# A change to a kernel

A Trainium2 kernel in raw Bass. Each change is traced through the code before it is run; then its result is given, and at the end why.

## The inputs

From the reference program:

~~~python
kernel_name = 'mk_conv_attn_hybrid_d2_conv_nchw512_r4_dbc99f'
~~~

The reference program's inputs, by name, type and shape:

~~~text
x: float32 [16, 128, 28, 28]
L0_conv_dw_w: float32 [128, 1, 3, 3]
L0_conv_dw_b: float32 [128]
L0_conv_bn1_g: float32 [128]
L0_conv_bn1_b: float32 [128]
L0_conv_bn1_m: float32 [128]
L0_conv_bn1_v: float32 [128]
L0_conv_pw_w: float32 [128, 128, 1, 1]
L0_conv_pw_b: float32 [128]
L0_conv_bn2_g: float32 [128]
L0_conv_bn2_b: float32 [128]
L0_conv_bn2_m: float32 [128]
L0_conv_bn2_v: float32 [128]
L1_attn_Wq: float32 [128, 128]
L1_attn_Wk: float32 [128, 128]
L1_attn_Wv: float32 [128, 128]
L1_ffn_Wr: float32 [128, 8]
L1_ffn_W1: float32 [8, 128, 512]
L1_ffn_b1: float32 [8, 512]
L1_ffn_W2: float32 [8, 512, 128]
L1_ffn_b2: float32 [8, 128]
~~~

## The kernel

This version passes the check below. Parts that the changes do not touch are left out, as marked.

~~~python
from contextlib import ExitStack
import concourse.bass as bass
from concourse import mybir
F32 = mybir.dt.float32
F16 = mybir.dt.float16
BF16 = mybir.dt.bfloat16
I32 = mybir.dt.int32
U32 = mybir.dt.uint32
ALU = mybir.AluOpType
ACT = mybir.ActivationFunctionType
AX = mybir.AxisListType
P = 128
IMAGES, SIDE = 16, 28
L = SIDE * SIDE
HALF = L // 2
TOKENS = IMAGES * L
TT, NT = 112, 7
PAD = SIDE + 2
TAPS = 9
PARTS, GROUP_CHANNELS = 4, 32
PLANE = PAD * PAD
EPS = 1e-5
BELOW_QK = 0.25 - 2.0 ** -26
GROUP = 4
DW_THRESH, PW_THRESH = 4.0, 0.001
V_THRESH = 0.3
E, HID = 8, 512
FC = HID // P
WSCALE = 64.0
TILE = 256
REGION = TOKENS + TILE
TILES = (2 * TOKENS + E * (TILE - 1)) // TILE
LEAST_TILES = 2 * TOKENS // TILE
XROWS = E * REGION + (TILES - LEAST_TILES + 1) * TILE
ROW = 2 * P + 6
SKIP = 1.0e6
MAXT = TOKENS // TILE + 1
BANK = 512
DEEP = 4
# ... lines 40 to 46 stand in the diff
SUM_DEEP, SUM_AHEAD = 4, 2
# ... lines 48 to 57 stand in the diff
GELU_HALF = FC // 2
WEIGHTS_AT = {1: (0, 1, 2, 3), 2: (4, 5), 3: (6, 7)}
FIRST_WEIGHTS = 4
HIGH_AT = {2: (0, 1, 2, 3), 3: (4, 5), 4: (6, 7)}
HIGH_OF = {n: k for k, ns in HIGH_AT.items() for n in ns}
LOADS_AT = {0: (0, 1, 2, 3), 1: (4, 5), 2: (6, 7)}
SPARE_AT = 4
CHANNEL_PARAMETERS = ("dw_b", "pw_b", "bn1_g", "bn1_b", "bn1_m", "bn1_v", "bn2_g", "bn2_b", "bn2_m", "bn2_v")
GN = 2 * NT
LOGITS = NT * P
NORMS = 2 * NT + 1
STEPS = IMAGES + 3
OVER_FIRST = (IMAGES * L - 2 * E * HID) // L
assert max(WEIGHTS_AT) < OVER_FIRST + 3 < 10
LOOP_FROM, LOOP_TO = 10, IMAGES - 2
SUM_PARTS = 7
DVE_STEPS = {"x": 4, "norm": 7, "z": 15}
def build(nc, a, out):
    xs16 = nc.dram_tensor("dispatched_rows", (XROWS, ROW), F16, kind="Internal").ap()
    xs = xs16.bitcast(U32)
    ys = nc.dram_tensor("expert_rows", (2 * TOKENS, P), F32, kind="Internal").ap()
    planes = nc.dram_tensor("conv_planes", (2, 2, P, PLANE), F16, kind="Internal").ap()
    x_img = a["x"].rearrange("b c h w -> b c (h w)")
    out_img = out.rearrange("b c h w -> b c (h w)")
    with ExitStack() as ctx:
        def sb(name, shape, dt):
            return ctx.enter_context(nc.sbuf_tensor(name, shape, dt))
        def sem(name):
            return ctx.enter_context(nc.semaphore(name))
        psum = [ctx.enter_context(nc.psum_tensor(f"pair_{n}", [P, 2 * BANK], F32)) for n in "abcd"]
        pa, pb, pc, pd = psum
        ident = sb("ident", [P, P], F32)
        ident16 = sb("ident16", [P, P], F16)
        group_avg = sb("group_avg", [P, P], F32)
        before = sb("before", [P, P], BF16)
        table_warm = sb("table_warm", [P, 1], F32)
        ones = sb("ones", [P, P], BF16)
        causal = sb("causal", [P, TT], BF16)
        w_t = sb("w_t", [P, 4, P], F32)
        chan = sb("chan", [P, 10], F32)
        dw_w = sb("dw_w", [P, PARTS, TAPS], F32)
        dw64 = sb("dw64", [P, PARTS, TAPS], F32)
        dw16 = sb("dw16", [P, PARTS, TAPS], F16)
        same = sb("same", [P, GROUP_CHANNELS], F32)
        bn = sb("bn", [P, 2, 8], F32)
        wr = sb("wr", [P, E], F32)
        wr_c = sb("wr_c", [P, E], F32)
        avg_all = sb("avg_all", [P, P], F32)
        w1 = sb("w1", [P, 2, E * HID], F16)
        w2 = sb("w2", [P, 2, E * HID], F16)
        b2 = sb("b2", [P, E * P], F16)
        b2_tmp = sb("b2_tmp", [1, 2, E * P], F16)
        two_rows = sb("two_rows", [P, P], F16)
        below_qk = sb("below_qk", [P, 1], F32)
        xb_x1 = sb("xb_x1", [P, 4 * L], F32)
        xb = xb_x1[:, 0:2 * L].rearrange("p (u l) -> p u l", u=2)
        x1 = xb_x1[:, 2 * L:4 * L].rearrange("p (u l) -> p u l", u=2)
        pad_words = PLANE + PARTS * PLANE
        conv_y = sb("conv_y", [P, pad_words + 3 * L], F32)
        plane = conv_y[:, 0:PLANE].bitcast(F16).rearrange("p (n c) -> p n c", n=2)
        padx = plane.rearrange("p n (h w) -> p n h w", h=PAD)
        stacked = conv_y[:, PLANE:pad_words].bitcast(F16).rearrange("p (u g c) -> p u g c", u=2, g=PARTS)
        stacked_rows = stacked.rearrange("p u g (h w) -> p u g h w", h=PAD)
        xn64 = conv_y[:, pad_words:pad_words + L]
        h1 = conv_y[:, pad_words + L:pad_words + 2 * L]
        h2 = conv_y[:, pad_words + 2 * L:pad_words + 3 * L]
        gs = sb("gs", [P, 32], F32)
        gst = sb("gst", [P, 12], F32)
        pw_masked = sb("pw_masked", [P, P], F32)
        st = sb("st", [TT, 2 * NT * 6], F32)
        ln = sb("ln", [TT, 5, 2 * NT], F32)
        var = sb("var", [P, NORMS], F32)
        root = sb("root", [P, NORMS], F32)
        newt = sb("newt", [P, 2, NORMS], F32)
        rstd = sb("rstd", [P, NORMS], F32)
        shift = sb("shift", [P, NORMS], F32)
        p1_area = sb("p1_area", [P, FETCHED * 2 * NT * P], F32)
        taken = [0]
        def part(words):
            taken[0] += words
# ... lines 138 to 148 left out
        t2_all = sb("t2_all", [P, IMAGES * L], F32)
        staged = t2_all[:, IMAGES * L - 2 * E * HID:IMAGES * L].rearrange("p (n e h) -> p n e h", n=2, e=E)
# ... lines 151 to 193 left out
        S = {n: sem(n) for n in (
# ... lines 195 to 202 left out
            "t2t_ready", "logit_read", "xn2_ready", "hi_ready", "lo_ready", "chosen_ready", "rank_ready", "rank_read",
# ... lines 204 to 215 left out
        PAIRS = IMAGES // 2
        def some(value):
            return not (isinstance(value, int) and value <= 0)
        class Step:
            def __init__(self, k, j, u, held=False):
                self.k, self.j, self.u, self.held = k, j, u, held
            def image(self, d):
                if isinstance(self.k, int) and not 0 <= self.k - d < IMAGES:
                    return None
                if isinstance(self.k, int) and self.held != (d == 4 and self.k - d >= HELD):
# ... lines 226 to 239 left out
        def weights_of(step):
            return WEIGHTS_AT.get(step.k, ()) if isinstance(step.k, int) else ()
        def table(engine, entries, t, count, most):
            if isinstance(t, int):
# ... lines 244 to 257 left out
        def _(sp):
# ... lines 259 to 303 left out
            def body(step):
# ... lines 305 to 307 left out
                if step.image(3):
                    i, _, u = step.image(3)
                    sp.wait_ge(S["t2_ready"], i + 1)
                    if isinstance(i, int) and i == OVER_FIRST:
                        sp.wait_ge(S["w_lo_ready"], 2 * E)
                    sp.dma_start(t2_all[:, bass.ds(i * L, L)], t2[:, u, :]).then_inc(S[f"t2_kept_{u}"], 16)
                    if not isinstance(i, int) or i + 2 < IMAGES:
# ... lines 315 to 318 left out
                if step.image(0) and (not isinstance(step.k, int) or step.k + 2 < IMAGES):
# ... lines 320 to 325 left out
                if isinstance(step.k, int):
# ... lines 327 to 352 left out
            y_img = ys.rearrange("(b p r) d -> b p (r d)", b=IMAGES, p=TT)
# ... lines 354 to 364 left out
            for t in range(AHEAD, TILES):
                if PADS_AT <= t < PADS_AT + E:
                    place_pad(t - PADS_AT)
# ... lines 368 to 383 left out
            for i in range(EARLY_IMAGES, IMAGES):
                load_y(i)
        @block.gpsimd
        def _(pool):
# ... lines 388 to 474 left out
            for t in range(TILES):
                for i in range(HELD, IMAGES):
                    at = HELD_AT[i - HELD] + 8
# ... lines 478 to 483 left out
        def _(pe):
# ... lines 485 to 517 left out
                    gate(f"stacked_{u}", 64 * j + 64)
                for tap in range(first, end):
                    ky, kx = tap // 3, tap % 3
                    for h in range(2):
                        for g in range(PARTS):
                            last = T.matmul(pa[g * GROUP_CHANNELS:(g + 1) * GROUP_CHANNELS, h * BANK:h * BANK + HALF], tap_w[:, g, tap, :],
                                            stacked_rows[:, u, g, ky + 14 * h:ky + 14 * h + 14, kx:kx + SIDE],
                                            start=(tap == 0), stop=(tap == TAPS - 1), tile_position=(0, g * GROUP_CHANNELS))
                if end == TAPS:
                    last.then_inc(S["conv_ready"], 1)
            def pointwise(step, i):
                if len(weights_of(step)) == 2:
                    pe.wait_ge(S["w_centred"], weights_of(step)[-1] + 1)
                if step.image(4):
                    pe.wait_ge(S["xn2_ready"], i - 2)
                pe.wait_ge(S["pwm_ready"], i + 1)
                pe.wait_ge(S["h1_ready"], i + 1)
                for h in range(2):
                    last = T.matmul(pd[:, h * BANK:h * BANK + HALF], pw_masked[:], h1[:, h * HALF:(h + 1) * HALF], start=True, stop=True)
                last.then_inc(S["pw_ready"], 1)
            def turn_x1(step, i, u):
                if isinstance(i, int) and i == 0:
                    pe.wait_ge(S["w_centred"], FIRST_WEIGHTS)
                if some(i):
                    pe.wait_ge(S["sq_ready"], i)
                pe.wait_ge(S["x1_ready"], i + 1)
                for t in range(NT):
                    last = T.transpose(pb[0:TT, t * P:(t + 1) * P], x1[:, u, t * TT:(t + 1) * TT], ident[:])
                last.then_inc(S["t1_ready"], 1)
            def turn_xn(i):
                pe.wait_ge(S["xn1_ready"], i + 1)
                for t in range(NT):
                    last = T.transpose(pb[:, t * P:t * P + TT], xn[:, t, :], ident[0:TT, 0:TT])
                last.then_inc(S["xnt_ready"], 1)
            def project(pair, w, ready):
                for c0, c1 in ((0, BANK), (BANK, L)):
                    last = T.matmul(pair[:, c0:c1], w_t[:, w, :], xt[:, c0:c1], start=True, stop=True)
                last.then_inc(S[ready], 1)
            def queries(step, i):
                if step.image(4):
                    pe.wait_ge(S["rank_read"], i - 1)
                pe.wait_ge(S["xt_ready"], i + 1)
                project(pb, 0, "q_ready")
            def keys(step, i):
                if step.image(1):
                    pe.wait_ge(S["h1_ready"], i + 2)
                project(pa, 1, "k_ready")
            def values(i):
                if some(i):
                    pe.wait_ge(S["t2_ready"], i)
                pe.wait_ge(S["xt_ready"], i + 1)
                for t in range(NT):
                    last = T.matmul(pc[0:TT, t * P:(t + 1) * P], xt[:, t * TT:(t + 1) * TT], w_t[:, 2, :], start=True, stop=True)
                last.then_inc(S["v_ready"], 1)
            def scores(step, i, ts):
                for t in ts:
                    width = L - t * TT
                    if t == 0:
                        pe.wait_ge(S["sk_ready"], i + 1)
                        pe.wait_ge(S["sq_ready"], i + 1)
                    if t == 1:
                        pe.wait_ge(S["sv_ready"], i + 1)
                        if step.image(0):
                            pe.wait_ge(S["gvar_ready"], i + 4)
                    if 2 <= t < 6:
                        pe.wait_ge(S["seen_ready"], i * NT + t - 1)
                    if t == 6:
                        pe.wait_ge(S["seen_ready"], i * NT + t)
                    for c0 in range(0, width, BANK):
                        c1 = min(c0 + BANK, width)
                        last = T.matmul(score_pair(t)[0:TT, c0:c1], sk[:, t * TT:(t + 1) * TT], sq[:, t * TT + c0:t * TT + c1], start=True, stop=True)
                    last.then_inc(S["score_ready"], 1)
            def attend(i):
                pe.wait_ge(S["tri_ready"], i + 1)
                pe.wait_ge(S["sv_ready"], i + 1)
                for h in range(2):
                    tiles = [t for t in range(NT) if t * TT < (h + 1) * HALF]
                    for t in tiles:
                        l0 = max(t * TT, h * HALF)
                        last = T.matmul(pc[:, h * BANK + l0 - h * HALF:h * BANK + HALF], sv[:, t * P:(t + 1) * P],
                                        seen[:, t * L + l0:t * L + (h + 1) * HALF], start=(t == 0), stop=(t == tiles[-1]))
                last.then_inc(S["att_ready"], 1)
            def turn_t2(i, u):
                pe.wait_ge(S["h2_ready"], min(i + 3, IMAGES) if isinstance(i, int) else i + 3)
                pe.wait_ge(S["t2_ready"], i + 1)
                for t in range(NT):
                    T.transpose(pd[0:TT, t * P:(t + 1) * P], t2[:, u, t * TT:(t + 1) * TT], ident[:])
            def logits(u):
                for t in range(NT):
                    last = T.matmul(pd[0:TT, LOGITS + t * E:LOGITS + (t + 1) * E], t2[:, u, t * TT:(t + 1) * TT], wr_c[:], start=True, stop=True)
                last.then_inc(S["t2t_ready"], 1)
            def rank(i, pair):
                pe.wait_ge(S["chosen_ready"], i + 1)
                T.matmul(pair[:, 0:(NT + 1) * E], before[0:TT, :], chosen[:, :], start=True, stop=False)
                for t in range(NT):
                    n_after = NT - t
                    last = T.matmul(pair[:, (t + 1) * E:(NT + 1) * E].rearrange("p (t e) -> p t e", e=E), ones[0:TT, :],
                                    chosen[:, t * E:(t + 1) * E].rearrange("p (k e) -> p k e", k=1).broadcast_to([TT, n_after, E]),
                                    start=False, stop=(t == NT - 1))
                last.then_inc(S["rank_ready"], 1)
            def body(step):
                norm, cnv, add, att, moe = (step.image(d) for d in range(5))
                if norm:
                    if isinstance(step.k, int) and step.k == 2:
                        pe.wait_ge(S["w_centred"], FIRST_WEIGHTS)
                    group_mean(norm[0])
                if isinstance(step.k, int) and step.k == 0:
                    turn_weights()
                if moe:
                    turn_t2(moe[0], moe[2])
                    logits(moe[2])
                if att:
                    scores(step, att[0], (0, 1))
                if add:
                    turn_x1(step, add[0], add[2])
                if att:
                    scores(step, att[0], (2, 3, 4, 5))
                if cnv:
                    conv(step, *cnv, 0, 2)
                if att:
                    scores(step, att[0], (6,))
                if cnv:
                    conv(step, *cnv, 2, 7)
                if att:
                    attend(att[0])
                if len(weights_of(step)) == 2:
                    weight_means(weights_of(step), step.k)
                if add:
                    turn_xn(add[0])
                if cnv:
                    conv(step, *cnv, 7, 9)
                if len(weights_of(step)) == 4:
                    weight_means(weights_of(step)[:2], step.k)
                if add:
                    values(add[0])
                if moe:
                    rank(moe[0], pb)
                if add:
                    keys(step, add[0])
                if cnv:
                    pointwise(step, cnv[0])
                if len(weights_of(step)) == 4:
                    weight_means(weights_of(step)[2:], step.k)
                if add:
                    queries(step, add[0])
            steps(pe, body)
            def held_t2(i):
                pe.wait_ge(S["h2_ready"], IMAGES)
                pe.wait_ge(S["rank_read"], i)
                pe.wait_ge(S["xn2_ready"], i)
                pe.wait_ge(S["t2_ready"], i + 1)
                for t in range(NT):
                    T.transpose(pa[0:TT, t * P:(t + 1) * P], t2[:, i % 2, t * TT:(t + 1) * TT], ident[:])
                for t in range(NT):
                    last = T.matmul(pa[0:TT, LOGITS + t * E:LOGITS + (t + 1) * E], t2[:, i % 2, t * TT:(t + 1) * TT], wr_c[:], start=True, stop=True)
                last.then_inc(S["t2t_ready"], 1)
            pe.wait_ge(S["tables_early"], 1)
            pe.wait_ge(S["b2_moved"], 32)
            pe.wait_ge(S["w_lo_ready"], 2 * E)
            pe.wait_ge(S["rank_read"], HELD)
            pe.wait_ge(S["xn2_ready"], HELD)
            def hidden(t):
                w0 = experts[t] * HID
                hp, slot = (pb, pc)[t % 2], t % DEEP
                if some(2 * (t - 1)):
                    pe.wait_ge(S["g_ready"], 2 * (t - 1))
# ... lines 684 to 711 left out
            pe.wait_ge(S["t2_ready"], IMAGES)
            hidden(1)
            for t in range(TILES):
                for i in range(HELD, IMAGES):
                    if t == HELD_AT[i - HELD]:
                        held_t2(i)
                    if t == HELD_AT[i - HELD] + 8:
                        pe.wait_ge(S["xn2_ready"], i + 1)
# ... lines 720 to 732 left out
            for i in range(IMAGES):
                turn_sum(i)
        @block.scalar
        def _(act):
# ... lines 737 to 751 left out
            def high_plane(i):
                if some(16 * i):
                    act.wait_ge(S["plane_out"], 16 * i)
                elif isinstance(i, int):
# ... lines 756 to 759 left out
            def first_relu(i):
                if isinstance(i, int) and i == 0:
# ... lines 762 to 795 left out
            def high_rows(i, j, u):
                if some(16 * 2 * NT * j):
                    act.wait_ge(S[f"sent_{u}"], 16 * 2 * NT * j)
                act.wait_ge(S["xn2_ready"], i + 1)
# ... lines 800 to 808 left out
            def body(step):
# ... lines 810 to 825 left out
                if isinstance(step.k, int) and step.k == 0:
# ... lines 827 to 831 left out
                if moe:
                    if some(moe[0]):
                        act.wait_ge(S["lo_ready"], moe[0])
                    norm_rows(xf, pd, NT, range(NT), "xn2_ready", P - 1)
                    high_rows(*moe)
                for n in HIGH_AT.get(step.k, ()) if isinstance(step.k, int) else ():
# ... lines 838 to 868 left out
            for t in range(TILES):
                for i in range(HELD, IMAGES):
                    at = HELD_AT[i - HELD]
# ... lines 872 to 876 left out
                    if at + 4 <= t < at + 8:
                        norm_rows(xf, pa, NT, range(2 * (t - at - 4), min(2 * (t - at - 3), NT)), "xn2_ready", P - 1)
# ... lines 879 to 886 left out
            for i in range(IMAGES):
                act.wait_ge(S["o_ready"], i + 1)
                act.dma_start(out_img[i], o[:, i % SUM_DEEP, :]).then_inc(S[f"out_{i % SUM_DEEP}"], 16)
            for u in range(SUM_DEEP):
                act.wait_ge(S[f"out_{u}"], 16 * IMAGES // SUM_DEEP)
        @block.vector
        def _(dve):
# ... lines 894 to 1085 left out
            def body(step):
                norm, cnv, add, att, moe = (step.image(d) for d in range(5))
                following = step.image(-1) if not isinstance(step.k, int) or step.k + 1 < IMAGES else None
# ... lines 1089 to 1103 left out
                if isinstance(step.k, int) and step.k == 0:
# ... lines 1105 to 1119 left out
                if isinstance(step.k, int) and step.k == 1:
# ... lines 1121 to 1126 left out
                for n in HIGH_AT.get(step.k, ()) if isinstance(step.k, int) else ():
# ... lines 1128 to 1138 left out
                if isinstance(step.k, int) and step.k == EARLY_IMAGES + 3:
                    keep_early()
                if isinstance(step.k, int) and step.k == EARLY_IMAGES + 4:
# ... lines 1142 to 1250 left out
            for t in range(TILES):
                for i in range(HELD, IMAGES):
                    at, step = HELD_AT[i - HELD], held_step(i)
# ... lines 1254 to 1267 left out
                if LATE_TABLES_AT <= t < LATE_TABLES_AT + LATE_PARTS:
                    late_tables(t - LATE_TABLES_AT)
# ... lines 1270 to 1293 left out
            for i in range(IMAGES):
                if i + SUM_AHEAD < IMAGES:
# ... lines 1296 to 1315 left out
~~~

## The check

Each version is built for the chip and then run in the instruction-level simulator with its race detector on. The run must end, and the outputs must be finite and agree with the reference within bounds. A version can fail by a data race, a semaphore race, a deadlock, NaN or inf, wrong values, a read of memory that it has not written, or a refusal by the build. The simulator fills memory that was never written with NaN and refuses most reads of bytes that still belong to an earlier tile.

## Change 1, to the kernel above

~~~diff
--- before.py
+++ after.py
@@ -40,7 +40,7 @@
 EARLY_IMAGES = 13
 EARLY = -(-(2 * EARLY_IMAGES * L - E * (TILE - 1)) // TILE)
 LATE = TILES - EARLY
-HELD = IMAGES - 2
+HELD = IMAGES - 1
 AHEAD = 4
 KNOWN = -(-((2 * EARLY_IMAGES * L + E * (TILE - 1)) // TILE + 1) // DEEP) * DEEP
 FETCHED, ROW_BUFFERS = 6, 8
@@ -48,10 +48,10 @@
 STORE_BATCHES = 4
 TAKE = 16
 STORE_DEEP = STORE_BATCHES * DEEP
-HELD_AT = (0, 12)
-LATE_TABLES_AT = 26
+HELD_AT = (0,)
+LATE_TABLES_AT = 14
 LATE_PARTS = 6
-PADS_AT = 44
+PADS_AT = 30
 SINGLY = 6 * DEEP
 POOL_CONSTS, FIRST_CONSTS = 31, 5
 W_LOADS = 16
~~~

### Trace

1. Hunks in order.
 - `HELD`: 14 to 15. It touches `Step.image(4)`, every `range(HELD, IMAGES)` loop, and PE's two waits `rank_read, HELD` and `xn2_ready, HELD`. Image 14 moves from the held path (`pa`) to the step path (`pd`, `pb`).
 - `HELD_AT`: (0, 12) to (0,). Image 15 is now handled at t=0 instead of 12.
 - `LATE_TABLES_AT`: 26 to 14. `PADS_AT`: 44 to 30.

2. Does a step exist for image 14? `STEPS = IMAGES + 3` = 19, so k runs 0..18. `image(4)` at k=18 gives 14, and `self.held != (d == 4 and 14 >= 15)` is False != False, so the image is returned. k=17 gives 13 as before. k=19, which image 15 would need, does not exist, and image 15 is still held. Every image gets exactly one turn. The dynamic loop ends at `LOOP_TO` = 14, so its highest image(4) is about 10, well under either HELD.

3. Index of `HELD_AT[i - HELD]`: the only i is 15, so the index is 0 and the one-entry tuple suffices. PE calls `held_t2(15)` at t=0 and waits `xn2_ready` 16 at t=8. ACT runs `norm_rows` at t=4..7 over ranges (0,2), (2,4), (4,6), (6,7): all seven tiles.

4. Can `turn_t2(14)` block? It waits `h2_ready` min(17, 16) = 16, reached by image 15's pointwise in step 16. Without the `min` it would wait for 17 and hang; the clamp closes that. `t2_ready` 15 comes from image 14's attention in step 17, whose PE work is already issued. No cycle is visible.

5. Is `pd` free at step 18? Step 17 wrote image 13's transposes and logits there. In ordinary steps `pointwise` waits `xn2_ready, i - 2`: in step 16, i=15 gives 13, covering image 12. Steps 17 and 18 have no cnv (images 16 and 17), so no such wait stands between image 13's pd and `turn_t2(14)`. Previously the next pd writer came after `pe.wait_ge(S["xn2_ready"], HELD)`. This is a real question.

6. Readers of pd for image 13. `rank(13, pb)` waits `chosen_ready` 14, which needs the logits, so that read should be over. The other reader is ACT, `norm_rows(xf, pd, ...)`. In step 17, PE also passes `xn1_ready` 16, `xt_ready` 16 for values and queries, `rank_read` 14 in `queries`, and `tri_ready` 15. At step 18 it needs `t2_ready` 15. If any of these comes from ACT work after its `if moe:` block, or from DVE after its low-plane work, the order is closed. The increments are in omitted lines. No fault is shown, and no close is printed.

7. `pb` at step 18: `rank(14, pb)` waits only `chosen_ready` 15. The last pb content is image 15's queries, and `scores(15)` at t=0 waits `sq_ready` 16 earlier on PE, so the queries were read. Image 13's rank was read by `rank_read` 14 before `queries` in step 17. pb is clean.

8. Do scores touch pd? t=0 waits `sk_ready` (keys in pa), and t=1 waits `sv_ready` (values in pc). t=2..5 wait for the tile two back, and t=6 waits for the previous one while conv holds pa. The pairs therefore appear to be pa and pc, so image 14's pd survives.

9. Tail: PE now waits `rank_read` 15 and `xn2_ready` 15. Step 18 should supply both through ACT's `norm_rows` and the DVE rank read. `held_t2(15)` writes pa after `t2_ready` 16, which follows all scores of image 15, and `xn2_ready` 15 is met. `hidden` uses pb and pc, freed by `rank_read` 15 and `t2_ready` 16.

10. Row buffers: `high_rows(14, 7, 0)` waits `sent_0` at 16·2·7·7 = 1568, the seven earlier even images, all sent by step 16. Image 15 uses `sent_1` at the same count. ACT's `lo_ready` 14 comes from image 13. All are reachable.

11. Tables: the old last held image began at 12 with late tables at 26, a gap of 14; now 0 and 14, the same gap. Pads fall at 30..37, eleven tiles or more after the last late part at 19. EARLY = ceil(18344/256) = 72, so late tiles begin after the pads. The waits inside `late_tables` and `place_pad` are left out.

12. Weighing: counts, indices and slots agree, and the `min(i + 3, IMAGES)` clamp fits exactly image 14 in step 18. The riskiest new access is `turn_t2(14)` over pd against ACT's read for image 13. Its ordering must come through ACT or DVE increments that are not printed; if it is missing, the result is a data race. The forecast is a pass, with that race as the main alternative.

Verdict before the run: it passes the check (chance of passing: 69 in 100).

### Result

The version failed with a data race.

~~~text
PsumBankConflict: PSUM bank conflict (core 0): PE WRITE(pair_d) and the earlier Activation READ(pair_d) both use PSUM bank 6, partitions 0-31, and nothing orders them: the earlier instruction is Activation instruction #481 and engine PE is only synchronized with Activation instructions through #477.
Prior Instruction I-18360 : ACT Activation out=[dt.float32@p1_area_set+2064:[[10752, 112], [1, 127]]] in=[dt.float32@pair_d_set+384:[[1024, 112], [1, 127]], dt.float32@shift_set+10:[[15, 112], [1, 1]], dt.float32@rstd_set+10:[[15, 112], [1, 1]], 0] func=ActivationFunctionType.Identity 
Current Instruction I-5329 :  PE Matmult wait:S[t2_ready]>=15 out=[dt.float32@pair_d_set:[[1024, 112], [1, 128]]] in=[dt.float32@ident_set:[[128, 128], [1, 128]], dt.float32@p1_area_set+3808:[[10752, 128], [1, 112]]] start_tensor_calc=True stop_tensor_calc=True is_transpose=True tile_size=(128, 128) tile_position=(0, 0) 
~~~

## Trying a fix

Steps 5, 6 and 12 found this: `turn_t2(14)`, the PE write with `t2_ready` >= 15, meets image 13's `norm_rows` read of tile 3 (`pair_d_set+384`), Activation #481 against #477. `HELD = IMAGES - 1` set it off. A wait for `xn2_ready` inside `turn_t2` supplies the order.

~~~diff
--- before.py
+++ after.py
@@ -600,4 +600,6 @@
             def turn_t2(i, u):
                 pe.wait_ge(S["h2_ready"], min(i + 3, IMAGES) if isinstance(i, int) else i + 3)
+                if some(i):
+                    pe.wait_ge(S["xn2_ready"], i)
                 pe.wait_ge(S["t2_ready"], i + 1)
                 for t in range(NT):
~~~

For image 14 the wait asks for count 14, which Activation gives after image 13's last read of `pd` in step 17, needing no PE work of step 18. In steps with `pointwise`, its wait in the step before already asked for that count, so no cycle arises there. The remaining risk is a second fault in left-out code of the vector engine, the late tables or the pads, moved by the change and so far hidden by this one. Chance of passing: 74 in 100.

The patched version passed the check.

The run confirms that waiting for `xn2_ready` in `turn_t2` closes the reported race and that no second fault shows in the simulator; the patched version was not run on a chip. The patch cures the fault. Only image 14 needs the new wait: for earlier images PE has already waited for that count, so it adds no order there. It gives up no needed overlap and keeps all of change 1. The forecast's place for the last increment rests on the left-out body of `norm_rows`.

## Why change 1 failed

The deciding rule, in the message and in the Trainium skill's "PSUM — Partial Sum Buffer", is that two engines on one bank and quadrant must be ordered. In ordinary steps `pe.wait_ge(S["xn2_ready"], i - 2)` in `pointwise` gave that order, and before the change the tail's wait with `HELD` = 14 did so after step 17. That page measured TensorE writes against ScalarE reads raising `PSUM_COLLISION`, with wrong data read. A chip would be harmed if the timing overlaps.

The trace in hindsight. Step 6 let the fault go. Step 5 had already found the hole: no `cnv` in step 17. Step 6 then listed `xn1_ready`, `xt_ready`, `tri_ready` and `rank_read`, and left open that one of them might follow ACT's read of `pd`. The failing run shows that none of them ordered it.

The printed code pointed the same way. `pointwise` carries `if step.image(4): pe.wait_ge(S["xn2_ready"], i - 2)` before it writes `pd`, although in ordinary steps PE has by then already passed `tri_ready`, `xn1_ready` and `xt_ready`. The `rank_read` wait in `queries` comes after `pointwise`, so this comparison does not speak to it. The tail repeats the guard with `HELD`. Such explicit waits suggest that no implied order was relied on.

Step 12 named this race as the main alternative but still put a pass ahead of it. Step 8's claim that the score pairs are `pa` and `pc` was a guess, since `score_pair` is not printed. Step 7 ruled `pb` clean without knowing whether scores use it. The patched version passed with both left as they were. The counts in steps 2, 3, 10 and 11 hold on recount.

To carry over. When a change lets a pipelined stage run one more drain step, find which earlier stage carried the wait that frees its PSUM pair, and check that this stage still runs in the step before. An unrelated wait closes the reuse only if its increment is shown to follow the read.
